# Front end reworked around an a-priori scale bound with pair-wise hi/lo splitting; last row group read straight from PSUM; Newton step on the reciprocal root

A Trainium2 kernel in raw Bass, reviewed for correctness before it was run.

## The reference

~~~python
import numpy as np
import jax
import jax.numpy as jnp
def _softmax(x, axis=-1):
    return jax.nn.softmax(x, axis=axis)
def _gelu(x):
    return jax.nn.gelu(x, approximate=True)
def _silu(x):
    return jax.nn.silu(x)
def _sigmoid(x):
    return jax.nn.sigmoid(x)
def _layernorm(x, axis=-1, eps=1e-05):
    m = jnp.mean(x, axis=axis, keepdims=True)
    v = jnp.var(x, axis=axis, keepdims=True)
    return (x - m) / jnp.sqrt(v + eps)
def _scatter_add(tgt, idx, src, axis=0):
    return tgt.at[idx].add(src)
def _segment_sum(src, seg, n):
    return jax.ops.segment_sum(src, seg, n)
kernel_name = 'mk_adj_resnorm_d1_adj_r2_177c25'
def setup_inputs(seed: int=0):
    np.random.seed(seed)
    _w = jnp.asarray
    def _rec_inputs():
        import jax
        import jax.numpy as jnp
        _gk = jax.random.key(seed)
        x = -0.0002928 + 1 * jax.random.normal(jax.random.fold_in(_gk, 1), (4096, 256), jnp.float32)
        _a = jax.random.bernoulli(jax.random.fold_in(_gk, 2), 0.000976562, (4096, 4096))
        _a = jnp.logical_or(_a, jnp.eye(4096, dtype=bool))
        _af = _a.astype(jnp.float32)
        adj = _af
        return (x, adj)
    x, adj = _rec_inputs()
    def _L0_gnn_setup():
        import jax, jax.numpy as jnp
        import numpy as np
        N = 4096
        F_IN = 256
        F_OUT = 256
        DENSITY = 0.01
        key = jax.random.key(seed)
        k_x, k_adj, k_w, k_b = jax.random.split(key, 4)
        input_features = jax.random.normal(k_x, (N, F_IN), dtype=jnp.float32)
        adj = (jax.random.uniform(k_adj, (N, N)) < DENSITY).astype(jnp.float32)
        idx = jnp.arange(N)
        adj = adj.at[idx, idx].set(1.0)
        W = jax.random.normal(k_w, (F_IN, F_OUT), dtype=jnp.float32) / np.sqrt(F_IN)
        b = jax.random.normal(k_b, (F_OUT,), dtype=jnp.float32) * 0.01
        return {'input_features': input_features, 'adj': adj, 'W': W, 'b': b}
    _L0_gnn_all = _L0_gnn_setup()
    _L0_gnn_in = {k: v for k, v in _L0_gnn_all.items() if k in ('W', 'b')}
    del _L0_gnn_all
    return {'x': x, 'adj': adj, 'L0_gnn_W': _L0_gnn_in['W'], 'L0_gnn_b': _L0_gnn_in['b']}
def reference(x, adj, L0_gnn_W, L0_gnn_b):
    import jax
    import jax.numpy as jnp
    def _L0_gnn_ref(input_features, adj, W, b):
        import jax, jax.numpy as jnp
        import numpy as np
        N = 4096
        F_IN = 256
        F_OUT = 256
        DENSITY = 0.01
        A = (adj != 0).astype(input_features.dtype)
        hidden = input_features @ W + b
        deg = jnp.sum(A, axis=0)
        return A @ hidden / deg[:, None]
    x = _layernorm(x + _L0_gnn_ref(x, adj, L0_gnn_W, L0_gnn_b), axis=-1)
    return x
_drawn_inputs = setup_inputs
def setup_inputs(seed=0):
    import zlib
    import numpy as np
    out = dict(_drawn_inputs(seed))
    spreads = {}
    factors = {'L0_gnn_b': 5.607}
    for name, (base, spread) in spreads.items():
        noise = np.random.default_rng([zlib.crc32(name.encode()), seed]).standard_normal(out[name].shape)
        drawn = base * np.exp(spread * noise) if base else spread * noise
        out[name] = jnp.asarray(drawn.astype(out[name].dtype))
    for name, factor in factors.items():
        out[name] = (out[name] * factor).astype(out[name].dtype)
    return out
~~~

## The kernel before

This version passed the check below.

~~~python
from contextlib import ExitStack
import concourse.bass as bass
from concourse import mybir
P = 128
QUADS = 4
QP = P // QUADS
WORD = 4
MARK = 4
STAGE = 4
RING = 8
BANKS = 4
X_CHUNKS = 4
SPLIT = 4
EPS = 1e-5
MASK_AT = (10, 12, 14)
F32, F16, F8 = mybir.dt.float32, mybir.dt.float16, mybir.dt.float8e5
U8, U16, U32 = mybir.dt.uint8, mybir.dt.uint16, mybir.dt.uint32
ALU, ACT, AX = mybir.AluOpType, mybir.ActivationFunctionType, mybir.AxisListType
def build(nc, x, adj, w, b, out):
    N, F = x.shape
    T = N // P
    GROUPS = T // WORD
    QC = N // QUADS
    KC = F // P
    PAIRS = T // 2
    XG = GROUPS // X_CHUNKS
    PRELOAD = RING
    assert T % RING == 0 and RING % STAGE == 0 and RING % BANKS == 0 and F == 256 and T * MARK < 256
    assert QC == GROUPS * QP * WORD and STAGE == WORD
    x_v = x.rearrange("(q m a e) f -> q a m (e f)", q=QUADS, m=GROUPS, a=QP, e=WORD)
    out_v = out.rearrange("(q m a e) f -> m q a (e f)", q=QUADS, m=GROUPS, a=QP, e=WORD)
    adj_v = adj.rearrange("(r m a e) (q c) -> m e q a r c", r=QUADS, m=GROUPS, a=QP, e=WORD, q=QUADS)
    w_v = w.rearrange("(c p) f -> p c f", c=KC)
    with ExitStack() as ctx:
        def sb(name, shape, dt):
            return ctx.enter_context(nc.sbuf_tensor(name, shape, dt))
        def sem(name):
            return ctx.enter_context(nc.semaphore(name))
        x_sb = sb("x_sb", [P, T, F], F32)
        g_sb = sb("g_sb", [P, T, F], F32)
        parts = sb("parts", [P, T, 2 * F], F16)
        adj_f = sb("adj_f", [P, STAGE, QUADS, QC], F32)
        mask8 = sb("mask8", [P, QUADS, QC], U8)
        maskT = sb("maskT", [P, RING, GROUPS, P], U32)
        hilo = sb("hilo", [P, 2, 2 * F], F32)
        deg_acc = sb("deg_acc", [P, GROUPS, P], U32)
        stats = sb("stats", [P, WORD, 6], F32)
        mv = sb("mv", [P, 2, WORD, 2], F32)
        std = sb("std", [P, 2, WORD], F32)
        rstd = sb("rstd", [P, 2, WORD], F32)
        shift = sb("shift", [P, 2, WORD], F32)
        rdeg4 = sb("rdeg4", [P, T], F32)
        deg4 = sb("deg4", [P, T], F32)
        inv_deg = sb("inv_deg", [P, T], F32)
        pair_max = sb("pair_max", [P, PAIRS], F32)
        col = sb("col", [P, 8], F32)
        early = parts[:].rearrange("p t f -> p (t f)").bitcast(F32)
        w_sb = early[:, 0:KC * F].rearrange("p (c f) -> p c f", c=KC)
        b_sb = early[:, 512:512 + F]
        ident = early[:, 768:768 + P]
        ones = early[:, 896:896 + P]
        xT_sb = early[:, 1024:2048].rearrange("p (k j n) -> p k j n", k=2, j=2 * KC)
        y_sb = adj_f[:, 0].rearrange("p g c -> p (g c)")[:, 0:2 * WORD * F].rearrange(
            "p (k e f) -> p k e f", k=2, e=WORD)
        part_max, all_max, lead, scale, unscale, eps = (col[:, i:i + 1] for i in range(6))
        agg = ctx.enter_context(nc.psum_tensor("agg", [P, BANKS, 2 * F], F32))
        xT_ps = ctx.enter_context(nc.psum_tensor("xT_ps", [P, 2, 2 * KC, P], F32))
        h_ps = ctx.enter_context(nc.psum_tensor("h_ps", [P, 2, 2, F], F32))
        w_landed = sem("w_landed")
        x_landed = [sem(f"x_landed{c}") for c in range(X_CHUNKS)]
        adj_landed = [sem(f"adj_landed{s}") for s in range(STAGE)]
        ident_zero, ident_ready = sem("ident_zero"), sem("ident_ready")
        zeros_ready = sem("zeros_ready")
        xT_ready, xT_copied = sem("xT_ready"), sem("xT_copied")
        h_ready, h_biased, h_maxed = sem("h_ready"), sem("h_biased"), sem("h_maxed")
        max_step, max_turned, max_spread = sem("max_step"), sem("max_turned"), sem("max_spread")
        scale_ready = sem("scale_ready")
        hi_ready, lo_ready = sem("hi_ready"), sem("lo_ready")
        mask_made, maskT_ready, deg_added = sem("mask_made"), sem("maskT_ready"), sem("deg_added")
        agg_full, agg_copied, g_ready = sem("agg_full"), sem("agg_copied"), sem("g_ready")
        deg_step = sem("deg_step")
        y_ready, stats_ready, mv_ready = sem("y_ready"), sem("stats_ready"), sem("mv_ready")
        std_ready, rstd_ready, shift_ready = sem("std_ready"), sem("rstd_ready"), sem("shift_ready")
        out_ready, out_stored = sem("out_ready"), sem("out_stored")
        def load_adj(queue, m, e, quads):
            for q in quads:
                queue.dma_start(adj_f[q * QP:(q + 1) * QP, e], adj_v[m, e, q]).then_inc(adj_landed[e], 16)
        def load_x(queue, quads):
            for c in range(X_CHUNKS):
                for q in quads:
                    queue.dma_start(
                        x_sb[q * QP:(q + 1) * QP, c * XG * WORD:(c + 1) * XG * WORD, :],
                        x_v[q, :, c * XG:(c + 1) * XG]).then_inc(x_landed[c], 16)
        block = ctx.enter_context(nc.Block())
        @block.sync
        def _(sp):
            sp.dma_start(w_sb, w_v).then_inc(w_landed, 16)
            load_x(sp, (0, 1))
            for e in range(STAGE):
                load_adj(sp, 0, e, (0, 1))
            with sp.Fori(1, GROUPS) as m:
                for e in range(WORD):
                    sp.wait_ge(mask_made, WORD * m + (e - STAGE + 1))
                    load_adj(sp, m, e, (0, 1))
            with sp.Fori(0, GROUPS) as m:
                sp.wait_ge(out_ready, WORD * m + WORD)
                for q in range(QUADS):
                    sp.dma_start(out_v[m, q], g_sb[q * QP:(q + 1) * QP, bass.ts(m, WORD), :]).then_inc(out_stored, 16)
            sp.wait_ge(out_stored, 16 * QUADS * GROUPS)
        @block.gpsimd
        def _(pool):
            nc.gpsimd.memset(ident, 0.0).then_inc(ident_zero, 1)
            pool.wait_ge(ident_zero, 1)
            nc.gpsimd.affine_select(out=ident, in_=ident, compare_op=ALU.not_equal, fill=1.0, base=0,
                                    pattern=[[-1, P]], channel_multiplier=1).then_inc(ident_ready, 1)
            with pool.Fori(0, T // 2) as i:
                for j in range(2):
                    pool.wait_ge(agg_copied, 2 * i + (j + 1))
                    nc.gpsimd.tensor_tensor(g_sb[:, bass.ds(2 * i + j, 1), :], hilo[:, j:j + 1, 0:F], hilo[:, j:j + 1, F:2 * F],
                                            ALU.add).then_inc(g_ready, 1)
        @block.scalar
        def _(act):
            act.dma_start(b_sb, b.rearrange("(a f) -> a f", a=1).broadcast_to([P, F])).then_inc(w_landed, 16)
            load_x(act, (2, 3))
            for e in range(STAGE):
                load_adj(act, 0, e, (2, 3))
            with act.Fori(0, PAIRS // 2) as i:
                for j in range(2):
                    act.wait_ge(xT_ready, 2 * i + (j + 1))
                    act.wait_ge(h_ready, 2 * i + (j - 1)) if j == 1 else act.wait_ge(h_ready, 2 * i)
                    nc.scalar.copy(xT_sb[:, j], xT_ps[:, j]).then_inc(xT_copied, 1)
            for e in range(STAGE, STAGE + len(MASK_AT)):
                act.wait_ge(mask_made, e - STAGE + 1)
                load_adj(act, e // WORD, e % WORD, (2, 3))
            act.wait_ge(scale_ready, 1)
            for c in range(T // SPLIT):
                nc.scalar.activation(parts[:, SPLIT * c:SPLIT * (c + 1), 0:F], g_sb[:, SPLIT * c:SPLIT * (c + 1), :],
                                     ACT.Copy, scale=scale).then_inc(hi_ready, 1)
            for e in range(STAGE + len(MASK_AT), PRELOAD):
                act.wait_ge(mask_made, e - STAGE + 1)
                load_adj(act, e // WORD, e % WORD, (2, 3))
            def copy_aggregate(t, k):
                act.wait_ge(agg_full, t + 1)
                act.wait_ge(g_ready, t - 1)
                nc.scalar.copy(hilo[:, k % 2], agg[:, k]).then_inc(agg_copied, 1)
            def normalise(m):
                act.wait_ge(shift_ready, m + 1)
                for e in range(WORD):
                    nc.scalar.activation(g_sb[:, WORD * m + e, :], y_sb[:, m % 2, e, :], ACT.Identity,
                                         scale=rstd[:, m % 2, e:e + 1],
                                         bias=shift[:, m % 2, e:e + 1]).then_inc(out_ready, 1)
            def root(m):
                act.wait_ge(mv_ready, WORD * m + WORD)
                nc.scalar.activation(std[:, m % 2], mv[:, m % 2, :, 1], ACT.Sqrt, bias=eps).then_inc(std_ready, 1)
            for t in range(BANKS):
                act.wait_ge(agg_full, t + 1)
                if t >= 2:
                    act.wait_ge(g_ready, t - 1)
                nc.scalar.copy(hilo[:, t % 2], agg[:, t]).then_inc(agg_copied, 1)
                act.wait_ge(mask_made, t + PRELOAD - STAGE + 1)
                load_adj(act, (t + PRELOAD) // WORD, t % WORD, (2, 3))
            with act.Fori(1, GROUPS - PRELOAD // WORD) as m:
                for e in range(WORD):
                    copy_aggregate(WORD * m + e, e)
                    act.wait_ge(mask_made, WORD * m + (e + PRELOAD - STAGE + 1))
                    load_adj(act, m + PRELOAD // WORD, e, (2, 3))
            done = T - PRELOAD
            for m in range(GROUPS - 1):
                copy_aggregate(done + m, (done + m) % BANKS)
                root(m)
                if m >= 1:
                    normalise(m - 1)
            copy_aggregate(T - 1, (T - 1) % BANKS)
            normalise(GROUPS - 2)
            root(GROUPS - 1)
            normalise(GROUPS - 1)
        @block.vector
        def _(dve):
            nc.vector.memset(deg_acc[:], 0).then_inc(zeros_ready, 1)
            nc.vector.memset(ones, 1.0).then_inc(zeros_ready, 1)
            nc.vector.memset(eps, EPS).then_inc(zeros_ready, 1)
            dve.wait_ge(w_landed, 32)
            def mask_slab(t, r, turn, first):
                dve.wait_ge(adj_landed[r % STAGE], 16 * QUADS * (turn + 1))
                if not (first and r == 0):
                    dve.wait_ge(maskT_ready, t)
                nc.vector.tensor_scalar(mask8[:], adj_f[:, r % STAGE], 0.0, float(MARK), ALU.not_equal,
                                        ALU.mult).then_inc(mask_made, 1)
                dve.wait_ge(mask_made, t + 1)
                if not first:
                    dve.wait_ge(agg_full, t - (RING - 1))
                nc.vector.transpose(
                    maskT[:, r].rearrange("p m (g a) -> p g m a", g=QUADS),
                    mask8[:].bitcast(U32).rearrange("p g (m a) -> p g m a", m=GROUPS)).then_inc(maskT_ready, 1)
                dve.wait_ge(maskT_ready, t + 1)
                if first and r == 0:
                    dve.wait_ge(zeros_ready, 3)
                else:
                    dve.wait_ge(deg_added, t)
                nc.vector.tensor_tensor(deg_acc[:].bitcast(U16), deg_acc[:].bitcast(U16),
                                        maskT[:, r].bitcast(U16), ALU.add).then_inc(deg_added, 1)
            def hidden_pair(u, k):
                h = g_sb[:, bass.ts(u, 2), :]
                dve.wait_ge(h_ready, u + 1)
                nc.vector.tensor_tensor(h, h_ps[:, k], b_sb.rearrange("p (k f) -> p k f", k=1).broadcast_to([P, 2, F]),
                                        ALU.add).then_inc(h_biased, 1)
                dve.wait_ge(h_biased, u + 1)
                nc.vector.tensor_reduce(pair_max[:, bass.ds(u, 1)], h, AX.XY, ALU.max,
                                        apply_absolute_value=True).then_inc(h_maxed, 1)
            with dve.Fori(0, PAIRS // 4) as i:
                for k in range(2):
                    hidden_pair(2 * i + k, k)
            for u in range(PAIRS // 2, PAIRS):
                hidden_pair(u, u % 2)
                if u in MASK_AT:
                    r = MASK_AT.index(u)
                    mask_slab(r, r, r // STAGE, True)
            dve.wait_ge(h_maxed, PAIRS)
            nc.vector.tensor_reduce(part_max, pair_max[:], AX.X, ALU.max).then_inc(max_step, 1)
            dve.wait_ge(max_turned, 1)
            nc.vector.tensor_reduce(all_max[0:1], xT_ps[0:1, 0, 0, :], AX.X, ALU.max).then_inc(max_step, 1)
            dve.wait_ge(max_spread, 1)
            nc.vector.tensor_scalar(lead, xT_ps[:, 1, 0, 0:1], 2.0 ** -100, None, ALU.max).then_inc(max_step, 1)
            dve.wait_ge(max_step, 3)
            nc.vector.tensor_scalar(unscale.bitcast(U32), lead.bitcast(U32), 0x7F800000, None,
                                    ALU.bitwise_and).then_inc(max_step, 1)
            dve.wait_ge(max_step, 4)
            nc.vector.reciprocal(lead, unscale).then_inc(max_step, 1)
            dve.wait_ge(max_step, 5)
            nc.vector.tensor_scalar(scale, lead, 2.0 ** 14, None, ALU.mult).then_inc(scale_ready, 1)
            dve.wait_ge(scale_ready, 1)
            for c in range(T // SPLIT):
                tiles = slice(SPLIT * c, SPLIT * (c + 1))
                dve.wait_ge(hi_ready, c + 1)
                nc.vector.scalar_tensor_tensor(out=parts[:, tiles, F:2 * F], in0=g_sb[:, tiles, :], scalar=scale,
                                               in1=parts[:, tiles, 0:F], op0=ALU.mult,
                                               op1=ALU.subtract).then_inc(lo_ready, 1)
            for r in range(len(MASK_AT), RING):
                mask_slab(r, r, r // STAGE, True)
            with dve.Fori(1, T // RING) as i:
                for r in range(RING):
                    mask_slab(RING * i + r, r, (RING // STAGE) * i + r // STAGE, False)
            dve.wait_ge(deg_added, T)
            deg_bytes = deg_acc[:].bitcast(U8).rearrange("p m (i e) -> p m e i", e=WORD)
            nc.vector.tensor_reduce(deg4[:].rearrange("p (m e) -> p m e", e=WORD), deg_bytes,
                                    AX.X, ALU.add).then_inc(deg_step, 1)
            dve.wait_ge(deg_step, 1)
            nc.vector.reciprocal(rdeg4[:], deg4[:]).then_inc(deg_step, 1)
            dve.wait_ge(deg_step, 2)
            nc.vector.tensor_scalar(inv_deg[:], rdeg4[:], unscale, float(MARK), ALU.mult, ALU.mult).then_inc(deg_step, 1)
            dve.wait_ge(deg_step, 3)
            def row_stats(m, k):
                for e in range(WORD):
                    t = WORD * m + e
                    dve.wait_ge(g_ready, t + 1)
                    nc.vector.scalar_tensor_tensor(out=y_sb[:, k, e, :], in0=g_sb[:, bass.ds(t, 1), :],
                                                   scalar=inv_deg[:, bass.ds(t, 1)],
                                                   in1=x_sb[:, bass.ds(t, 1), :], op0=ALU.mult,
                                                   op1=ALU.add).then_inc(y_ready, 1)
                    dve.wait_ge(y_ready, t + 1)
                    nc.vector.bn_stats(stats[:, e, :], y_sb[:, k, e, :]).then_inc(stats_ready, 1)
                    dve.wait_ge(deg_step, 3)
                    dve.wait_ge(stats_ready, t + 1)
                    nc.vector.bn_aggr(mv[:, k, e, :], stats[:, e, :]).then_inc(mv_ready, 1)
            def row_factors(m, k):
                dve.wait_ge(std_ready, m + 1)
                nc.vector.reciprocal(rstd[:, k], std[:, k]).then_inc(rstd_ready, 1)
                dve.wait_ge(rstd_ready, m + 1)
                nc.vector.scalar_tensor_tensor(out=shift[:, k], in0=mv[:, k, :, 0], scalar=-1.0, in1=rstd[:, k],
                                               op0=ALU.mult, op1=ALU.mult).then_inc(shift_ready, 1)
            row_stats(0, 0)
            row_stats(1, 1)
            row_factors(0, 0)
            with dve.Fori(1, GROUPS // 2) as i:
                for k in range(2):
                    dve.wait_ge(out_ready, WORD * (2 * i + (k - 1)))
                    row_stats(2 * i + k, k)
                    row_factors(2 * i + (k - 1), 1 - k)
            row_factors(GROUPS - 1, 1)
        @block.tensor
        def _(pe):
            pe.wait_ge(ident_ready, 1)
            pe.wait_ge(w_landed, 32)
            for u in range(PAIRS + 1):
                if u < PAIRS:
                    if u % (PAIRS // X_CHUNKS) == 0:
                        pe.wait_ge(x_landed[u // (PAIRS // X_CHUNKS)], 16 * QUADS)
                    if u >= 2:
                        pe.wait_ge(xT_copied, u - 1)
                    for j in range(2 * KC):
                        last = nc.tensor.transpose(xT_ps[:, u % 2, j, :], x_sb[:, 2 * u + j // KC, (j % KC) * P:(j % KC + 1) * P], ident)
                    last.then_inc(xT_ready, 1)
                if u >= 1:
                    v = u - 1
                    pe.wait_ge(xT_copied, v + 1)
                    if v >= 2:
                        pe.wait_ge(h_biased, v - 1)
                    for k in range(2):
                        for c in range(KC):
                            last = nc.tensor.matmul(h_ps[:, v % 2, k, :], xT_sb[:, v % 2, KC * k + c, :], w_sb[:, c, :],
                                                    start=(c == 0), stop=(c == KC - 1))
                    last.then_inc(h_ready, 1)
            pe.wait_ge(max_step, 1)
            nc.tensor.transpose(xT_ps[0:1, 0, 0, :], part_max, ident).then_inc(max_turned, 1)
            pe.wait_ge(max_step, 2)
            pe.wait_ge(zeros_ready, 3)
            nc.tensor.matmul(xT_ps[:, 1, 0, 0:1], ones[0:1, :], all_max[0:1, :], start=True,
                             stop=True).then_inc(max_spread, 1)
            def aggregate(t, r, first):
                if not first:
                    pe.reg_add(slabs_turned, slabs_turned, 1)
                    pe.reg_add(slabs_copied, slabs_copied, 1)
                    pe.wait_ge(lo_ready, T // SPLIT)
                    pe.wait_ge(maskT_ready, slabs_turned)
                    pe.wait_ge(agg_copied, slabs_copied)
                else:
                    pe.wait_ge(maskT_ready, t + 1)
                    if r >= BANKS:
                        pe.wait_ge(agg_copied, t - (BANKS - 1))
                for k in range(T):
                    if first and r == 0 and k % SPLIT == 0:
                        pe.wait_ge(lo_ready, k // SPLIT + 1)
                    words = maskT[:, r, k // WORD, :].bitcast(F8)
                    last = nc.tensor.matmul(agg[:, r % BANKS, :], words[:, k % WORD::WORD], parts[:, k, :],
                                            start=(k == 0), stop=(k == T - 1))
                last.then_inc(agg_full, 1)
            for r in range(RING):
                aggregate(r, r, True)
            slabs_turned, slabs_copied = pe.alloc_register("slabs_turned"), pe.alloc_register("slabs_copied")
            pe.reg_mov(slabs_turned, RING)
            pe.reg_mov(slabs_copied, RING - BANKS)
            with pe.Fori(1, T // RING) as i:
                for r in range(RING):
                    aggregate(RING * i + r, r, False)
_INS = ["x", "adj", "L0_gnn_W", "L0_gnn_b"]
_OUTS = [((4096, 256), "float32")]
def kernel(**inputs):
    import numpy as _np
    import concourse.bacc as _bacc
    from concourse import mybir as _mybir
    from concourse.bass_utils import run_bass_kernel_spmd as _run
    nc = _bacc.Bacc("TRN2", target_bir_lowering=False, num_devices=1)
    arrays, args = {}, []
    for name in _INS:
        a = _np.ascontiguousarray(inputs[name])
        arrays[f"in_{name}_dram"] = a
        args.append(nc.dram_tensor(f"in_{name}_dram", a.shape, _mybir.dt.from_np(a.dtype), kind="ExternalInput").ap())
    for i, (shape, dtype) in enumerate(_OUTS):
        dt = _mybir.dt.from_np(_np.dtype(dtype))
        args.append(nc.dram_tensor(f"out_{i}_dram", shape, dt, kind="ExternalOutput").ap())
    build(nc, *args)
    r = _run(nc, [arrays], core_ids=[0])
    got = tuple(r.results[0][f"out_{i}_dram"] for i in range(len(_OUTS)))
    return got[0]
~~~

## The change

The fp16 scale no longer waits for the measured maximum of every hidden tile. It comes from the bound 256·max|x|·max|W| + max|b|, so hi/lo splitting starts at pair 6 and overlaps the remaining hidden matmuls. Early operands move from `parts` into ring slots 6 and 7 of `maskT`, so `parts` can be written while they are still live. At the tail, the last four slabs skip the ScalarE copy and GpSimd add: VectorE adds both halves directly from PSUM. One Newton iteration refines 1/sqrt(var + eps).

~~~diff
--- before.py
+++ after.py
@@ -8,12 +8,12 @@
 MARK = 4
 STAGE = 4
 RING = 8
 BANKS = 4
-X_CHUNKS = 4
-SPLIT = 4
+X_CHUNKS = (1, 3, 4)
+TURN, SPREAD, SPLIT = 4, 5, 6
+MASK_AT, TURN_AT = 12, 13
 EPS = 1e-5
-MASK_AT = (10, 12, 14)
 F32, F16, F8 = mybir.dt.float32, mybir.dt.float16, mybir.dt.float8e5
 U8, U16, U32 = mybir.dt.uint8, mybir.dt.uint16, mybir.dt.uint32
 ALU, ACT, AX = mybir.AluOpType, mybir.ActivationFunctionType, mybir.AxisListType
 def build(nc, x, adj, w, b, out):
@@ -22,12 +22,18 @@
     GROUPS = T // WORD
     QC = N // QUADS
     KC = F // P
     PAIRS = T // 2
-    XG = GROUPS // X_CHUNKS
+    X_FROM = [sum(X_CHUNKS[:c]) for c in range(len(X_CHUNKS) + 1)]
     PRELOAD = RING
     assert T % RING == 0 and RING % STAGE == 0 and RING % BANKS == 0 and F == 256 and T * MARK < 256
     assert QC == GROUPS * QP * WORD and STAGE == WORD
+    split_after, k = [[] for _ in range(PAIRS + 1)], 0
+    for u in range(SPLIT, PAIRS):
+        while k <= u - 1 and len(split_after[u]) < 2:
+            split_after[u].append(k)
+            k += 1
+    split_after[PAIRS] = list(range(k, PAIRS))
     x_v = x.rearrange("(q m a e) f -> q a m (e f)", q=QUADS, m=GROUPS, a=QP, e=WORD)
     out_v = out.rearrange("(q m a e) f -> m q a (e f)", q=QUADS, m=GROUPS, a=QP, e=WORD)
     adj_v = adj.rearrange("(r m a e) (q c) -> m e q a r c", r=QUADS, m=GROUPS, a=QP, e=WORD, q=QUADS)
     w_v = w.rearrange("(c p) f -> p c f", c=KC)
@@ -35,8 +41,11 @@
         def sb(name, shape, dt):
             return ctx.enter_context(nc.sbuf_tensor(name, shape, dt))
         def sem(name):
             return ctx.enter_context(nc.semaphore(name))
+        agg = ctx.enter_context(nc.psum_tensor("agg", [P, BANKS, 2 * F], F32))
+        xT_ps = ctx.enter_context(nc.psum_tensor("xT_ps", [P, 2, 2 * KC, P], F32))
+        h_ps = ctx.enter_context(nc.psum_tensor("h_ps", [P, 2, 2, F], F32))
         x_sb = sb("x_sb", [P, T, F], F32)
         g_sb = sb("g_sb", [P, T, F], F32)
         parts = sb("parts", [P, T, 2 * F], F16)
         adj_f = sb("adj_f", [P, STAGE, QUADS, QC], F32)
@@ -49,54 +58,57 @@
         std = sb("std", [P, 2, WORD], F32)
         rstd = sb("rstd", [P, 2, WORD], F32)
         shift = sb("shift", [P, 2, WORD], F32)
         rdeg4 = sb("rdeg4", [P, T], F32)
+        newton = sb("newton", [P, 2, WORD], F32)
         deg4 = sb("deg4", [P, T], F32)
         inv_deg = sb("inv_deg", [P, T], F32)
-        pair_max = sb("pair_max", [P, PAIRS], F32)
-        col = sb("col", [P, 8], F32)
-        early = parts[:].rearrange("p t f -> p (t f)").bitcast(F32)
+        x_max = sb("x_max", [P, GROUPS], F32)
+        col = sb("col", [P, 12], F32)
+        early = maskT[:, RING - 2:RING].rearrange("p r m n -> p (r m n)").bitcast(F32)
         w_sb = early[:, 0:KC * F].rearrange("p (c f) -> p c f", c=KC)
         b_sb = early[:, 512:512 + F]
         ident = early[:, 768:768 + P]
         ones = early[:, 896:896 + P]
         xT_sb = early[:, 1024:2048].rearrange("p (k j n) -> p k j n", k=2, j=2 * KC)
         y_sb = adj_f[:, 0].rearrange("p g c -> p (g c)")[:, 0:2 * WORD * F].rearrange(
             "p (k e f) -> p k e f", k=2, e=WORD)
-        part_max, all_max, lead, scale, unscale, eps = (col[:, i:i + 1] for i in range(6))
-        agg = ctx.enter_context(nc.psum_tensor("agg", [P, BANKS, 2 * F], F32))
-        xT_ps = ctx.enter_context(nc.psum_tensor("xT_ps", [P, 2, 2 * KC, P], F32))
-        h_ps = ctx.enter_context(nc.psum_tensor("h_ps", [P, 2, 2, F], F32))
+        part_max, all_max, both_max = col[:, 0:2], col[:, 2:4], col[:, 4:6]
+        b_max, lead, scale, unscale, eps = (col[:, i:i + 1] for i in range(6, 11))
+        max_rows, max_cols = agg[0:1, 2, 0:2 * P].rearrange("p (k n) -> p k n", k=2), agg[:, 3, 0:2]
         w_landed = sem("w_landed")
-        x_landed = [sem(f"x_landed{c}") for c in range(X_CHUNKS)]
+        x_landed = [sem(f"x_landed{c}") for c in range(len(X_CHUNKS))]
         adj_landed = [sem(f"adj_landed{s}") for s in range(STAGE)]
         ident_zero, ident_ready = sem("ident_zero"), sem("ident_ready")
         zeros_ready = sem("zeros_ready")
         xT_ready, xT_copied = sem("xT_ready"), sem("xT_copied")
-        h_ready, h_biased, h_maxed = sem("h_ready"), sem("h_biased"), sem("h_maxed")
+        h_ready, h_biased, x_maxed = sem("h_ready"), sem("h_biased"), sem("x_maxed")
         max_step, max_turned, max_spread = sem("max_step"), sem("max_turned"), sem("max_spread")
         scale_ready = sem("scale_ready")
         hi_ready, lo_ready = sem("hi_ready"), sem("lo_ready")
         mask_made, maskT_ready, deg_added = sem("mask_made"), sem("maskT_ready"), sem("deg_added")
         agg_full, agg_copied, g_ready = sem("agg_full"), sem("agg_copied"), sem("g_ready")
         deg_step = sem("deg_step")
+        hi_added = sem("hi_added")
         y_ready, stats_ready, mv_ready = sem("y_ready"), sem("stats_ready"), sem("mv_ready")
-        std_ready, rstd_ready, shift_ready = sem("std_ready"), sem("rstd_ready"), sem("shift_ready")
+        std_ready, newton_step, shift_ready = sem("std_ready"), sem("newton_step"), sem("shift_ready")
         out_ready, out_stored = sem("out_ready"), sem("out_stored")
         def load_adj(queue, m, e, quads):
             for q in quads:
                 queue.dma_start(adj_f[q * QP:(q + 1) * QP, e], adj_v[m, e, q]).then_inc(adj_landed[e], 16)
-        def load_x(queue, quads):
-            for c in range(X_CHUNKS):
-                for q in quads:
-                    queue.dma_start(
-                        x_sb[q * QP:(q + 1) * QP, c * XG * WORD:(c + 1) * XG * WORD, :],
-                        x_v[q, :, c * XG:(c + 1) * XG]).then_inc(x_landed[c], 16)
+        def load_x(queue, c, quads):
+            for q in quads:
+                queue.dma_start(x_sb[q * QP:(q + 1) * QP, X_FROM[c] * WORD:X_FROM[c + 1] * WORD, :],
+                                x_v[q, :, X_FROM[c]:X_FROM[c + 1]]).then_inc(x_landed[c], 16)
+        def x_chunk_of(group):
+            return max(c for c in range(len(X_CHUNKS)) if X_FROM[c] <= group)
         block = ctx.enter_context(nc.Block())
         @block.sync
         def _(sp):
+            load_x(sp, 0, (0, 1))
             sp.dma_start(w_sb, w_v).then_inc(w_landed, 16)
-            load_x(sp, (0, 1))
+            for c in range(1, len(X_CHUNKS)):
+                load_x(sp, c, (0, 1))
             for e in range(STAGE):
                 load_adj(sp, 0, e, (0, 1))
             with sp.Fori(1, GROUPS) as m:
                 for e in range(WORD):
@@ -112,34 +124,38 @@
             nc.gpsimd.memset(ident, 0.0).then_inc(ident_zero, 1)
             pool.wait_ge(ident_zero, 1)
             nc.gpsimd.affine_select(out=ident, in_=ident, compare_op=ALU.not_equal, fill=1.0, base=0,
                                     pattern=[[-1, P]], channel_multiplier=1).then_inc(ident_ready, 1)
-            with pool.Fori(0, T // 2) as i:
+            with pool.Fori(0, (T - WORD) // 2) as i:
                 for j in range(2):
                     pool.wait_ge(agg_copied, 2 * i + (j + 1))
                     nc.gpsimd.tensor_tensor(g_sb[:, bass.ds(2 * i + j, 1), :], hilo[:, j:j + 1, 0:F], hilo[:, j:j + 1, F:2 * F],
                                             ALU.add).then_inc(g_ready, 1)
         @block.scalar
         def _(act):
+            load_x(act, 0, (2, 3))
             act.dma_start(b_sb, b.rearrange("(a f) -> a f", a=1).broadcast_to([P, F])).then_inc(w_landed, 16)
-            load_x(act, (2, 3))
-            for e in range(STAGE):
-                load_adj(act, 0, e, (2, 3))
-            with act.Fori(0, PAIRS // 2) as i:
-                for j in range(2):
-                    act.wait_ge(xT_ready, 2 * i + (j + 1))
-                    act.wait_ge(h_ready, 2 * i + (j - 1)) if j == 1 else act.wait_ge(h_ready, 2 * i)
-                    nc.scalar.copy(xT_sb[:, j], xT_ps[:, j]).then_inc(xT_copied, 1)
-            for e in range(STAGE, STAGE + len(MASK_AT)):
-                act.wait_ge(mask_made, e - STAGE + 1)
-                load_adj(act, e // WORD, e % WORD, (2, 3))
-            act.wait_ge(scale_ready, 1)
-            for c in range(T // SPLIT):
-                nc.scalar.activation(parts[:, SPLIT * c:SPLIT * (c + 1), 0:F], g_sb[:, SPLIT * c:SPLIT * (c + 1), :],
+            for c in range(1, len(X_CHUNKS)):
+                load_x(act, c, (2, 3))
+            def split_hi(u):
+                act.wait_ge(h_biased, u + 1)
+                nc.scalar.activation(parts[:, 2 * u:2 * u + 2, 0:F], g_sb[:, 2 * u:2 * u + 2, :],
                                      ACT.Copy, scale=scale).then_inc(hi_ready, 1)
-            for e in range(STAGE + len(MASK_AT), PRELOAD):
-                act.wait_ge(mask_made, e - STAGE + 1)
-                load_adj(act, e // WORD, e % WORD, (2, 3))
+            for u in range(PAIRS):
+                act.wait_ge(xT_ready, u + 1)
+                if u >= 2:
+                    act.wait_ge(h_ready, u - 1)
+                nc.scalar.copy(xT_sb[:, u % 2], xT_ps[:, u % 2]).then_inc(xT_copied, 1)
+                if u % 2 == 0 and u // 2 < STAGE:
+                    load_adj(act, 0, u // 2, (2, 3))
+                for k in split_after[u]:
+                    act.wait_ge(scale_ready, 1)
+                    split_hi(k)
+            for k in split_after[PAIRS]:
+                split_hi(k)
+            for t in range(STAGE, PRELOAD):
+                act.wait_ge(mask_made, t - STAGE + 1)
+                load_adj(act, t // WORD, t % WORD, (2, 3))
             def copy_aggregate(t, k):
                 act.wait_ge(agg_full, t + 1)
                 act.wait_ge(g_ready, t - 1)
                 nc.scalar.copy(hilo[:, k % 2], agg[:, k]).then_inc(agg_copied, 1)
@@ -163,80 +179,104 @@
                 for e in range(WORD):
                     copy_aggregate(WORD * m + e, e)
                     act.wait_ge(mask_made, WORD * m + (e + PRELOAD - STAGE + 1))
                     load_adj(act, m + PRELOAD // WORD, e, (2, 3))
-            done = T - PRELOAD
-            for m in range(GROUPS - 1):
-                copy_aggregate(done + m, (done + m) % BANKS)
+            copies = list(range(T - PRELOAD, T - WORD))
+            for t in copies[:2]:
+                copy_aggregate(t, t % BANKS)
+            for m in range(GROUPS):
                 root(m)
                 if m >= 1:
                     normalise(m - 1)
-            copy_aggregate(T - 1, (T - 1) % BANKS)
-            normalise(GROUPS - 2)
-            root(GROUPS - 1)
+                if m + 2 < len(copies):
+                    copy_aggregate(copies[m + 2], copies[m + 2] % BANKS)
             normalise(GROUPS - 1)
         @block.vector
         def _(dve):
             nc.vector.memset(deg_acc[:], 0).then_inc(zeros_ready, 1)
             nc.vector.memset(ones, 1.0).then_inc(zeros_ready, 1)
             nc.vector.memset(eps, EPS).then_inc(zeros_ready, 1)
             dve.wait_ge(w_landed, 32)
-            def mask_slab(t, r, turn, first):
+            def mask_bytes(t, r, turn, first):
                 dve.wait_ge(adj_landed[r % STAGE], 16 * QUADS * (turn + 1))
                 if not (first and r == 0):
                     dve.wait_ge(maskT_ready, t)
                 nc.vector.tensor_scalar(mask8[:], adj_f[:, r % STAGE], 0.0, float(MARK), ALU.not_equal,
                                         ALU.mult).then_inc(mask_made, 1)
+            def turn_mask(t, r, first):
                 dve.wait_ge(mask_made, t + 1)
                 if not first:
                     dve.wait_ge(agg_full, t - (RING - 1))
                 nc.vector.transpose(
                     maskT[:, r].rearrange("p m (g a) -> p g m a", g=QUADS),
                     mask8[:].bitcast(U32).rearrange("p g (m a) -> p g m a", m=GROUPS)).then_inc(maskT_ready, 1)
+            def count_edges(t, r, first):
                 dve.wait_ge(maskT_ready, t + 1)
                 if first and r == 0:
                     dve.wait_ge(zeros_ready, 3)
                 else:
                     dve.wait_ge(deg_added, t)
                 nc.vector.tensor_tensor(deg_acc[:].bitcast(U16), deg_acc[:].bitcast(U16),
                                         maskT[:, r].bitcast(U16), ALU.add).then_inc(deg_added, 1)
-            def hidden_pair(u, k):
-                h = g_sb[:, bass.ts(u, 2), :]
+            def mask_slab(t, r, turn, first):
+                mask_bytes(t, r, turn, first)
+                turn_mask(t, r, first)
+                count_edges(t, r, first)
+            def hidden_pair(u):
                 dve.wait_ge(h_ready, u + 1)
-                nc.vector.tensor_tensor(h, h_ps[:, k], b_sb.rearrange("p (k f) -> p k f", k=1).broadcast_to([P, 2, F]),
+                nc.vector.tensor_tensor(g_sb[:, 2 * u:2 * u + 2, :], h_ps[:, u % 2],
+                                        b_sb.rearrange("p (k f) -> p k f", k=1).broadcast_to([P, 2, F]),
                                         ALU.add).then_inc(h_biased, 1)
-                dve.wait_ge(h_biased, u + 1)
-                nc.vector.tensor_reduce(pair_max[:, bass.ds(u, 1)], h, AX.XY, ALU.max,
-                                        apply_absolute_value=True).then_inc(h_maxed, 1)
-            with dve.Fori(0, PAIRS // 4) as i:
-                for k in range(2):
-                    hidden_pair(2 * i + k, k)
-            for u in range(PAIRS // 2, PAIRS):
-                hidden_pair(u, u % 2)
-                if u in MASK_AT:
-                    r = MASK_AT.index(u)
-                    mask_slab(r, r, r // STAGE, True)
-            dve.wait_ge(h_maxed, PAIRS)
-            nc.vector.tensor_reduce(part_max, pair_max[:], AX.X, ALU.max).then_inc(max_step, 1)
-            dve.wait_ge(max_turned, 1)
-            nc.vector.tensor_reduce(all_max[0:1], xT_ps[0:1, 0, 0, :], AX.X, ALU.max).then_inc(max_step, 1)
-            dve.wait_ge(max_spread, 1)
-            nc.vector.tensor_scalar(lead, xT_ps[:, 1, 0, 0:1], 2.0 ** -100, None, ALU.max).then_inc(max_step, 1)
-            dve.wait_ge(max_step, 3)
-            nc.vector.tensor_scalar(unscale.bitcast(U32), lead.bitcast(U32), 0x7F800000, None,
-                                    ALU.bitwise_and).then_inc(max_step, 1)
-            dve.wait_ge(max_step, 4)
-            nc.vector.reciprocal(lead, unscale).then_inc(max_step, 1)
-            dve.wait_ge(max_step, 5)
-            nc.vector.tensor_scalar(scale, lead, 2.0 ** 14, None, ALU.mult).then_inc(scale_ready, 1)
-            dve.wait_ge(scale_ready, 1)
-            for c in range(T // SPLIT):
-                tiles = slice(SPLIT * c, SPLIT * (c + 1))
-                dve.wait_ge(hi_ready, c + 1)
-                nc.vector.scalar_tensor_tensor(out=parts[:, tiles, F:2 * F], in0=g_sb[:, tiles, :], scalar=scale,
-                                               in1=parts[:, tiles, 0:F], op0=ALU.mult,
+            def max_x(m):
+                dve.wait_ge(x_landed[x_chunk_of(m)], 16 * QUADS)
+                nc.vector.tensor_reduce(x_max[:, m:m + 1], x_sb[:, WORD * m:WORD * (m + 1), :], AX.XY, ALU.max,
+                                        apply_absolute_value=True).then_inc(x_maxed, 1)
+            def split_lo(u):
+                dve.wait_ge(hi_ready, u + 1)
+                nc.vector.scalar_tensor_tensor(out=parts[:, 2 * u:2 * u + 2, F:2 * F], in0=g_sb[:, 2 * u:2 * u + 2, :],
+                                               scalar=scale, in1=parts[:, 2 * u:2 * u + 2, 0:F], op0=ALU.mult,
                                                op1=ALU.subtract).then_inc(lo_ready, 1)
-            for r in range(len(MASK_AT), RING):
+            nc.vector.tensor_reduce(part_max[:, 1:2], w_sb, AX.XY, ALU.max,
+                                    apply_absolute_value=True).then_inc(max_step, 1)
+            nc.vector.tensor_reduce(b_max, b_sb, AX.X, ALU.max, apply_absolute_value=True).then_inc(max_step, 1)
+            for u in range(PAIRS):
+                hidden_pair(u)
+                for m in range(2 * u, min(2 * u + 2, GROUPS)):
+                    max_x(m)
+                if u == TURN:
+                    dve.wait_ge(x_maxed, GROUPS)
+                    nc.vector.tensor_reduce(part_max[:, 0:1], x_max[:], AX.X, ALU.max).then_inc(max_step, 1)
+                if u == SPREAD:
+                    dve.wait_ge(max_turned, 1)
+                    nc.vector.tensor_reduce(all_max[0:1], max_rows, AX.X, ALU.max).then_inc(max_step, 1)
+                if u == SPLIT:
+                    dve.wait_ge(max_spread, 1)
+                    nc.vector.tensor_copy(both_max, max_cols).then_inc(max_step, 1)
+                    dve.wait_ge(max_step, 5)
+                    nc.vector.tensor_tensor(lead, both_max[:, 0:1], both_max[:, 1:2], ALU.mult).then_inc(max_step, 1)
+                    dve.wait_ge(max_step, 6)
+                    nc.vector.scalar_tensor_tensor(out=unscale, in0=lead, scalar=float(F), in1=b_max, op0=ALU.mult,
+                                                   op1=ALU.add).then_inc(max_step, 1)
+                    dve.wait_ge(max_step, 7)
+                    nc.vector.tensor_scalar(lead, unscale, 2.0 ** -100, 2.0 ** 120, ALU.max, ALU.min).then_inc(max_step, 1)
+                    dve.wait_ge(max_step, 8)
+                    nc.vector.tensor_scalar(unscale.bitcast(U32), lead.bitcast(U32), 0x7F800000, None,
+                                            ALU.bitwise_and).then_inc(max_step, 1)
+                    dve.wait_ge(max_step, 9)
+                    nc.vector.reciprocal(lead, unscale).then_inc(max_step, 1)
+                    dve.wait_ge(max_step, 10)
+                    nc.vector.tensor_scalar(scale, lead, 2.0 ** 14, None, ALU.mult).then_inc(scale_ready, 1)
+                    dve.wait_ge(scale_ready, 1)
+                for k in split_after[u]:
+                    split_lo(k)
+                if u == MASK_AT:
+                    mask_bytes(0, 0, 0, True)
+                if u == TURN_AT:
+                    turn_mask(0, 0, True)
+            for k in split_after[PAIRS]:
+                split_lo(k)
+            count_edges(0, 0, True)
+            for r in range(1, RING):
                 mask_slab(r, r, r // STAGE, True)
             with dve.Fori(1, T // RING) as i:
                 for r in range(RING):
                     mask_slab(RING * i + r, r, (RING // STAGE) * i + r // STAGE, False)
@@ -248,44 +288,66 @@
             nc.vector.reciprocal(rdeg4[:], deg4[:]).then_inc(deg_step, 1)
             dve.wait_ge(deg_step, 2)
             nc.vector.tensor_scalar(inv_deg[:], rdeg4[:], unscale, float(MARK), ALU.mult, ALU.mult).then_inc(deg_step, 1)
             dve.wait_ge(deg_step, 3)
-            def row_stats(m, k):
+            def row_stats(m, k, last=False):
                 for e in range(WORD):
                     t = WORD * m + e
-                    dve.wait_ge(g_ready, t + 1)
-                    nc.vector.scalar_tensor_tensor(out=y_sb[:, k, e, :], in0=g_sb[:, bass.ds(t, 1), :],
-                                                   scalar=inv_deg[:, bass.ds(t, 1)],
-                                                   in1=x_sb[:, bass.ds(t, 1), :], op0=ALU.mult,
-                                                   op1=ALU.add).then_inc(y_ready, 1)
+                    y, factor = y_sb[:, k, e, :], inv_deg[:, bass.ds(t, 1)]
+                    if last:
+                        dve.wait_ge(agg_full, t + 1)
+                        nc.vector.scalar_tensor_tensor(out=y, in0=agg[:, e, 0:F], scalar=factor, in1=x_sb[:, t, :],
+                                                       op0=ALU.mult, op1=ALU.add).then_inc(hi_added, 1)
+                        dve.wait_ge(hi_added, e + 1)
+                        nc.vector.scalar_tensor_tensor(out=y, in0=agg[:, e, F:2 * F], scalar=factor, in1=y,
+                                                       op0=ALU.mult, op1=ALU.add).then_inc(y_ready, 1)
+                    else:
+                        dve.wait_ge(g_ready, t + 1)
+                        nc.vector.scalar_tensor_tensor(out=y, in0=g_sb[:, bass.ds(t, 1), :], scalar=factor,
+                                                       in1=x_sb[:, bass.ds(t, 1), :], op0=ALU.mult,
+                                                       op1=ALU.add).then_inc(y_ready, 1)
                     dve.wait_ge(y_ready, t + 1)
                     nc.vector.bn_stats(stats[:, e, :], y_sb[:, k, e, :]).then_inc(stats_ready, 1)
                     dve.wait_ge(deg_step, 3)
                     dve.wait_ge(stats_ready, t + 1)
                     nc.vector.bn_aggr(mv[:, k, e, :], stats[:, e, :]).then_inc(mv_ready, 1)
             def row_factors(m, k):
+                var, inv, t = mv[:, k, :, 1], rstd[:, k], newton[:, k]
                 dve.wait_ge(std_ready, m + 1)
-                nc.vector.reciprocal(rstd[:, k], std[:, k]).then_inc(rstd_ready, 1)
-                dve.wait_ge(rstd_ready, m + 1)
-                nc.vector.scalar_tensor_tensor(out=shift[:, k], in0=mv[:, k, :, 0], scalar=-1.0, in1=rstd[:, k],
+                nc.vector.reciprocal(std[:, k], std[:, k]).then_inc(newton_step, 1)
+                dve.wait_ge(newton_step, 4 * m + 1)
+                nc.vector.scalar_tensor_tensor(out=t, in0=var, scalar=EPS, in1=std[:, k], op0=ALU.add,
+                                               op1=ALU.mult).then_inc(newton_step, 1)
+                dve.wait_ge(newton_step, 4 * m + 2)
+                nc.vector.scalar_tensor_tensor(out=inv, in0=t, scalar=-0.5, in1=std[:, k], op0=ALU.mult,
+                                               op1=ALU.mult).then_inc(newton_step, 1)
+                dve.wait_ge(newton_step, 4 * m + 3)
+                nc.vector.scalar_tensor_tensor(out=inv, in0=inv, scalar=1.5, in1=std[:, k], op0=ALU.add,
+                                               op1=ALU.mult).then_inc(newton_step, 1)
+                dve.wait_ge(newton_step, 4 * m + 4)
+                nc.vector.scalar_tensor_tensor(out=shift[:, k], in0=mv[:, k, :, 0], scalar=-1.0, in1=inv,
                                                op0=ALU.mult, op1=ALU.mult).then_inc(shift_ready, 1)
             row_stats(0, 0)
             row_stats(1, 1)
             row_factors(0, 0)
-            with dve.Fori(1, GROUPS // 2) as i:
+            with dve.Fori(1, GROUPS // 2 - 1) as i:
                 for k in range(2):
                     dve.wait_ge(out_ready, WORD * (2 * i + (k - 1)))
                     row_stats(2 * i + k, k)
                     row_factors(2 * i + (k - 1), 1 - k)
+            for m in (GROUPS - 2, GROUPS - 1):
+                dve.wait_ge(out_ready, WORD * (m - 1))
+                row_stats(m, m % 2, m == GROUPS - 1)
+                row_factors(m - 1, 1 - m % 2)
             row_factors(GROUPS - 1, 1)
         @block.tensor
         def _(pe):
             pe.wait_ge(ident_ready, 1)
             pe.wait_ge(w_landed, 32)
             for u in range(PAIRS + 1):
                 if u < PAIRS:
-                    if u % (PAIRS // X_CHUNKS) == 0:
-                        pe.wait_ge(x_landed[u // (PAIRS // X_CHUNKS)], 16 * QUADS)
+                    if 2 * u % WORD == 0 and 2 * u // WORD in X_FROM:
+                        pe.wait_ge(x_landed[X_FROM.index(2 * u // WORD)], 16 * QUADS)
                     if u >= 2:
                         pe.wait_ge(xT_copied, u - 1)
                     for j in range(2 * KC):
                         last = nc.tensor.transpose(xT_ps[:, u % 2, j, :], x_sb[:, 2 * u + j // KC, (j % KC) * P:(j % KC + 1) * P], ident)
@@ -299,28 +361,32 @@
                         for c in range(KC):
                             last = nc.tensor.matmul(h_ps[:, v % 2, k, :], xT_sb[:, v % 2, KC * k + c, :], w_sb[:, c, :],
                                                     start=(c == 0), stop=(c == KC - 1))
                     last.then_inc(h_ready, 1)
-            pe.wait_ge(max_step, 1)
-            nc.tensor.transpose(xT_ps[0:1, 0, 0, :], part_max, ident).then_inc(max_turned, 1)
-            pe.wait_ge(max_step, 2)
-            pe.wait_ge(zeros_ready, 3)
-            nc.tensor.matmul(xT_ps[:, 1, 0, 0:1], ones[0:1, :], all_max[0:1, :], start=True,
-                             stop=True).then_inc(max_spread, 1)
+                if u == TURN + 1:
+                    pe.wait_ge(max_step, 3)
+                    for k in range(2):
+                        last = nc.tensor.transpose(max_rows[:, k, :], part_max[:, k:k + 1], ident)
+                    last.then_inc(max_turned, 1)
+                if u == SPREAD + 1:
+                    pe.wait_ge(zeros_ready, 3)
+                    pe.wait_ge(max_step, 4)
+                    nc.tensor.matmul(max_cols, ones[0:1, :], all_max[0:1, :], start=True,
+                                     stop=True).then_inc(max_spread, 1)
             def aggregate(t, r, first):
                 if not first:
                     pe.reg_add(slabs_turned, slabs_turned, 1)
                     pe.reg_add(slabs_copied, slabs_copied, 1)
-                    pe.wait_ge(lo_ready, T // SPLIT)
+                    pe.wait_ge(lo_ready, PAIRS)
                     pe.wait_ge(maskT_ready, slabs_turned)
                     pe.wait_ge(agg_copied, slabs_copied)
                 else:
                     pe.wait_ge(maskT_ready, t + 1)
                     if r >= BANKS:
                         pe.wait_ge(agg_copied, t - (BANKS - 1))
                 for k in range(T):
-                    if first and r == 0 and k % SPLIT == 0:
-                        pe.wait_ge(lo_ready, k // SPLIT + 1)
+                    if first and r == 0 and k % 2 == 0:
+                        pe.wait_ge(lo_ready, k // 2 + 1)
                     words = maskT[:, r, k // WORD, :].bitcast(F8)
                     last = nc.tensor.matmul(agg[:, r % BANKS, :], words[:, k % WORD::WORD], parts[:, k, :],
                                             start=(k == 0), stop=(k == T - 1))
                 last.then_inc(agg_full, 1)
~~~

## The check

The check is the build for the chip, then a run in the instruction-level simulator with its race detector on. The run must end, and the outputs must be finite and agree with the reference within bounds. The ways it can end:

A. it passes
B. a data race: two accesses to the same memory (SBUF, PSUM or DRAM) that nothing orders, a PSUM bank conflict among them
C. a semaphore race: a wait that different increments can meet, or an increment or clear that is not ordered with a wait and can change what the wait sees
D. deadlock or hang: instructions wait on each other for ever, whether the build finds the cycle, the simulator stops, or the run times out
E. NaN or inf turns up in an output or on the way
F. wrong values: finite, but they differ from the reference by more than the check allows
G. a read of memory that was never written or still holds another tile's data, or an access out of bounds
H. the build refuses the kernel: no space, an operand or instruction that the hardware rules do not allow, or a check of the builder such as low-precision accumulation
I. the chip stops the program with an error

## The review, before the run

Sizes: T=32, GROUPS=8, PAIRS=16, `X_FROM`=[0,1,4,8]. `split_after` is [0,1],[2,3],[4,5],[6,7],[8,9] for u=6..10, one entry each for u=11..15 (10 to 14), and [15] at the end. Every k ≤ u-1 and the order is sequential, so `lo_ready` k//2+1 names the right pair.

**Aliasing of `early` (highest risk).** w, b, ident and ones fill `maskT` slot 6; `xT_sb` fills slot 7. The first overwrite is `turn_mask(6, 6, True)`, which has no `agg_full` wait.
- PE reads of w, ident and `xT_sb` end by `h_ready` 16, which `hidden_pair(15)` waits for.
- The `ones` read ends by `max_spread`.
- The last `b_sb` read is closed by `h_biased` 16 → `split_hi(15)` → `hi_ready` 16 → `split_lo(15)`.
- The memset is closed by `zeros_ready` 3 in `count_edges(0, 0, True)`.

**Maxima in `agg` banks 2 and 3.**
- PE waits `max_step` 3 (w, b and x reductions), then writes `max_rows`. DVE reads it after `max_turned`.
- PE waits `max_step` 4 before `max_cols`. DVE copies that out (`max_step` 5) long before the first `lo_ready`, which precedes `aggregate(2)` and `aggregate(3)`.
- Steps 5 to 10 each have a matching wait, all incremented by DVE in order.

**Front-end deadlock.**
- PE stalls at u=5 for DVE u=4, whose `h_ready` 5 is already issued. The stall at u=6 is the same one step later.
- ACT at u=6 posts `xT_copied` 7 before blocking on `scale_ready`. PE u=7 can therefore post `h_ready` 7, and DVE reaches the scale.
- `xT_ps`, `xT_sb` and `h_ps` are guarded by `xT_copied` u-1, `h_ready` u-1 and `h_biased` v-1, the correct two-deep counts.

**x loads.** Four DMAs per chunk give 64. PE waits at u=0, 2 and 8, which start groups 0, 1 and 4. `max_x` covers m=0..7 over u=0..3.

**Mask ring.** `adj_landed` still gets exactly 64 per turn. ACT issues turn 0 at u=0,2,4,6 without a gate. Slab t≥4 waits for `mask_made` t-3. The waits of `mask_slab` survive the split into three functions.

**Tail counts.**
- GpSimd runs 14×2=28 adds. ACT copies t=0..27, so `agg_copied` reaches 28. PE's `slabs_copied` for t=31 is 4+24=28.
- `copy_aggregate` 24 and 25 precede `root(0)`; 26 and 27 follow in m=0 and m=1. Nothing they need depends on a later root.
- `row_stats(6)` needs `g_ready` 28, which is met.
- `row_stats(7)` reads bank e after `agg_full` 29+e. t=28+e is that bank's last writer, and ACT's earlier copy was a precondition of that write. `hi_added` orders the in-place second add.

**Reuse in the normalisation.**
- y slot k at m waits `out_ready` 4(m-1), so `normalise(m-2)` is done. ACT runs `root(m-1)` before it, which also closes `stats`; `mv` is closed by `shift_ready` m-1, which `normalise(m-2)` waits for.
- `std` is now inverted in place. `root(m+2)` follows `normalise(m)`, which waits for `shift_ready` m+1, which follows all four Newton steps.
- `newton_step` gains exactly 4 per m; the waits are 4m+1 to 4m+4. `rstd` and `shift` are overwritten two groups later, after the needed `out_ready`.
- `row_factors(7)` needs `std_ready` 8 from `root(7)`, which needs only `row_stats(7)`. No cycle.

**Numerics.** The bound is about 256·5·0.28 ≈ 360, giving unscale 256 and scale 64. Scaled |h| stays below 2^15, inside fp16. For h near 1 the hi ulp is 2^-4 and lo resolves about 2^-16, near 2^-22 relative. `inv = (-0.5·v·r² + 1.5)·r` is the correct Newton form.

**Space and operands.** SBUF holds 204 KiB plus about 0.75 KiB, within the roughly 208 KiB the Trainium skill's SBUF page gives as usable. PSUM is 4+2+2 banks. The new DVE operations take at most one PSUM tensor, as the skill's PSUM page requires. The shape mismatch in the x DMA already occurs in the previous `load_x` and in the stores.

The least trusted place is slots 6 and 7 of `maskT`, where safety rests on transitive ordering through three engines. The chain closes.

Chances: A 87%, B 4%, C 1%, D 2%, E 1%, F 2%, G 1%, H 2%, I 0%.

Forecast: A

## The result

The version passed the check.

## An earlier try

An earlier version of this change failed with a data race:

~~~text
RaceCondition: Single-core race (core 0)
WRITE(parts) without proper synchronization with prior op READ(parts) which is PE instruction #67, but this WRITE is only synchronized with PE instructions through #63.
Prior Instruction I-1290 :  PE Matmult out=[dt.float32@xT_ps_set+384:[[1024, 128], [1, 128]]] in=[dt.float32@parts_set+768:[[8192, 128], [1, 128]], dt.float32@x_sb_set+4480:[[8192, 128], [1, 128]]] start_tensor_calc=True stop_tensor_calc=True is_transpose=True tile_size=(128, 128) tile_position=(0, 0)  update:S[xT_ready]++1
Current Instruction I-260 : ACT Activation wait:S[h_biased]>=2 out=[dt.float16@parts_set+1024:[[16384, 128], [512, 2], [1, 256]]] in=[dt.float32@g_sb_set+512:[[8192, 128], [1, 512]], 0, dt.float32@col_set+8:[[12, 128], [1, 1]], 0] func=ActivationFunctionType.Copy  update:S[hi_ready]++1
~~~

From that version to this one:

~~~diff
--- before.py
+++ after.py
@@ -64,7 +64,7 @@
         inv_deg = sb("inv_deg", [P, T], F32)
         x_max = sb("x_max", [P, GROUPS], F32)
         col = sb("col", [P, 12], F32)
-        early = parts[:].rearrange("p t f -> p (t f)").bitcast(F32)
+        early = maskT[:, RING - 2:RING].rearrange("p r m n -> p (r m n)").bitcast(F32)
         w_sb = early[:, 0:KC * F].rearrange("p (c f) -> p c f", c=KC)
         b_sb = early[:, 512:512 + F]
         ident = early[:, 768:768 + P]
~~~

## Why

The riskiest place is where the early operands live. `w_sb`, `b_sb`, `ident`, `ones` and `xT_sb` take 2048 fp32 words. They now fill ring slots 6 and 7 of `maskT`: 1024 words in slot 6 and the 1024 words of `xT_sb` in slot 7.

The earlier try decides this point. It differs only in the `early` line, which kept these operands in `parts`, and it failed with a race. There, `split_hi(1)` writes the hi halves of tiles 2 and 3. In fp32 words these are 512–639 (half of `b_sb`) and 768–895 (all of `ident`).

Counting PE calls from one, #63 is the last hidden matmul of trip u=7, and #67 is the last transpose of u=8. The tool's `x_sb_set+4480` is tile 17, second half, which agrees. Besides `x_landed[2]`, trip u=8 waits before that transpose only for `xT_copied` 7. ACT posts that at its own u=6, before it waits for `scale_ready`. The scale orders the write only behind `h_ready` 7, which is #63.

By reading, a wait alone would not have saved that layout. The u=9 transposes, the later matmuls and `hidden_pair(7)` would still have read overwritten `ident`, `w_sb` and `b_sb` (not run).

In the passing version the first mask write to slot 6 is `turn_mask(6, 6, True)`, and slot 7's comes after it. It sits on DVE after these waits:
- `hidden_pair(15)` waits for `h_ready` 16, so PE has finished with `w_sb`, `ident` and `xT_sb`.
- `max_spread` has been awaited, so `ones` is free.
- `split_lo(15)` waits for `hi_ready` 16, which follows `h_biased` 16, so the last read of `b_sb` is complete.

Turning slab 6 before `hidden_pair(15)` would clobber operands still in use (not run).

**Front-end waits.** In ACT trip u=6, `nc.scalar.copy(xT_sb[:, u % 2], ...)` precedes `act.wait_ge(scale_ready, 1)`. PE can therefore do the matmuls of pair 6 at u=7 and post `h_ready` 7. DVE's `hidden_pair(6)` waits for that before it computes the scale. With the copy placed after the scale wait, the three engines would wait in a ring (not run).

**Borrowed PSUM.** `max_rows` and `max_cols` lie in `agg` banks 2 and 3. DVE reads them after `max_turned` and `max_spread`, and does so before the first `lo_ready`. `aggregate(0)` waits for `lo_ready`, and slabs 2 and 3 come later on PE.

**Tail.** ACT copies slabs 0–27 and GpSimd makes 14×2 = 28 adds. PE's last `agg_copied` wait is t−3 = 28. `row_stats(7)` reads bank e after `agg_full` 29+e. A GpSimd loop left at `T // 2` would wait for an `agg_copied` that never reaches 29 (not run).

**Numbers.** `unscale` is the power of two at or below the bound on |h|. With `scale` = 2^14/`unscale`, scaled values stay under 2^15, inside fp16.

The pass does not show how much error margin remains. No run perturbs the front-end waits, tail counts, bound or Newton step, so what each contributes rests on reading.

## On a chip

No chip run is shown. The Trainium skill's page "ScalarE: Activation LUTs" gives `Sqrt` a loose generation budget, so the root's accuracy on silicon is open, although by the code the Newton step reduces its error, using the variance in `mv`. The skill's PSUM page makes two engines on one bank and quadrant at the same time a hardware error; by the code, the semaphores keep the borrowed banks and the tail reads apart.

## The review in hindsight

The forecast was right. The deciding step was to put the aliasing of `early` first and close it operand by operand against `turn_mask(6, 6, True)`. That same layout question is what failed in the earlier try. The review followed `b_sb` through `h_biased` 16, `split_hi(15)`, `hi_ready` 16 and `split_lo(15)` rather than leaning on DVE program order alone, and it covered `ones` separately through `max_spread`.

The front-end check was also sound. It noted that ACT posts `xT_copied` 7 before blocking on `scale_ready`, which frees PE to post `h_ready` 7. The tail counts of 28 copies, 28 adds and a last wait of 28 agree with the code. No real flaw was found; the numerics use estimated input maxima, but the fp16 limit follows from the power-of-two scale for any maxima whose bound stays within the 2^120 clamp.

## What to carry to other kernels

When a change moves a write earlier to overlap two phases, list everything that shares the written bytes and find the last read of each on every engine. Storage that was dead under the old schedule may be live under the new one, as the earlier try's write over `ident` showed. If the old contents are still needed after the new write, moving the alias to a buffer that is first written later is one repair, and the chain from each last reader to that first write must then be traced.
